# A change to a kernel

A Trainium2 kernel in raw Bass. Each change is traced through the code before it is run; then its result is given, and at the end why.

## The inputs

From the reference program:

~~~python
kernel_name = 'mk_xattn_ffn_d1_seqx_r8_850fe9'
~~~

The reference program's inputs, by name, type and shape:

~~~text
x: float32 [32, 64, 128]
ctx_1024: float32 [32, 64, 128]
mask_BxS2_ff1: float32 [32, 64]
L0_xattn_Wq: float32 [8, 128, 128]
L0_xattn_Wk: float32 [8, 128, 128]
L0_xattn_Wv: float32 [8, 128, 128]
L0_xattn_Wo: float32 [1024, 128]
L0_xattn_W1: float32 [128, 256]
L0_xattn_b1: float32 [256]
L0_xattn_W2: float32 [256, 128]
L0_xattn_b2: float32 [128]
L0_xattn_gamma: float32 [2]
L0_xattn_beta: float32 [2]
L0_ffn_router_w: float32 [16, 128]
L0_ffn_bias: float32 [16]
L0_ffn_gate_w: float32 [16, 128, 128]
L0_ffn_up_w: float32 [16, 128, 128]
L0_ffn_down_w: float32 [16, 128, 128]
L0_ffn_sh_gate_w: float32 [128, 256]
L0_ffn_sh_up_w: float32 [128, 256]
L0_ffn_sh_down_w: float32 [256, 128]
~~~

## The kernel

This version passes the check below. Parts that the changes do not touch are left out, as marked.

~~~python
from contextlib import ExitStack
import concourse.bass as bass
import concourse.mybir as mybir
import numpy as np
F32 = mybir.dt.float32
F32R = mybir.dt.float32r
ALU = mybir.AluOpType
ACT = mybir.ActivationFunctionType
AX = mybir.AxisListType
P = 128
NB, SEQ = 32, 64
T = NB * SEQ
NT = T // P
CH = 4
TPC = NT // CH
CW = T // CH
BPC = NB // CH
NH = 8
HP = NH // 2
NF = 2
NSH = 2
NE = 16
NX = NSH + NE
NG, EPG = 4, 4
TOPK = 4
MARK, TAKEN = 3.0e38, -3.0e38
ROUTE_SCALE = 2.5
BIG = 1.0e30
EPS_IN, EPS_ATTN = 1e-5, 1e-14
SRING = 3
LAG = 4
STEPS = 2 * CH
FEW = 2 * STEPS
def build(nc, x, ctx_in, mask, wq, wk, wv, wo, w1, b1, w2, b2, gamma, beta,
          router_w, bias, gate_w, up_w, down_w, sh_gate, sh_up, sh_down, out):
    es = ExitStack()
    with es:
        es.enter_context(nc.allow_non_contiguous_dma(reason="two small vectors"))
        def sb(name, shape, dt=F32):
            return es.enter_context(nc.sbuf_tensor(name, shape, dt))
        def sem(name):
            return es.enter_context(nc.semaphore(name))
# ... lines 43 to 57 left out
        w_exp = sb("w_exp", [P, NX, 3 * P])
# ... lines 59 to 61 left out
        qk_hi, qk_lo = sb("qk_hi", [P, NH, P], F32R), sb("qk_lo", [P, NH, P], F32R)
        vo_hi, vo_lo = sb("vo_hi", [P, NH * P], F32R), sb("vo_lo", [P, NH * P], F32R)
        xnT_hi, xnT_lo = sb("xnT_hi", [P, CW], F32R), sb("xnT_lo", [P, CW], F32R)
        cT_hi, cT_lo = sb("cT_hi", [P, CW], F32R), sb("cT_lo", [P, CW], F32R)
        cT_m = sb("cT_m", [P, CW + SEQ])
        q_T = sb("q_T", [P, BPC, NH, SEQ])
# ... lines 68 to 88 left out
        rstd_g = [sb(f"rstd_g{i}", [P, TPC]) for i in range(4)]
        xn, x1, ffn_n, xm = cen
        b2_beta = sb("b2_beta", [P, P])
        we_hi = [sb(f"we_hi{i}", [P, 3 * P], F32R) for i in range(2)]
        we_lo = [sb(f"we_lo{i}", [P, 3 * P], F32R) for i in range(2)]
        we_hi += [w[:, 0:3 * P] for w in (xnT_hi, cT_hi)]
        we_lo += [w[:, 0:3 * P] for w in (xnT_lo, cT_lo)]
        comb = [wqk_in[:].rearrange("p a h k -> p (a h k)"), wvo_in[:].rearrange("p a h k -> p (a h k)")]
        wT_flat = wT[:].rearrange("p a h k -> p (a h k)").rearrange("p (n t) -> p n t", t=CW)
        silu, s_u, act = ([wT_flat[:, 2 * a + i, :] for i in range(2)] for a in range(3))
        act_hi = [w[:].rearrange("p h k -> p (h k)")[:, i * CW:(i + 1) * CW] for w in (qk_hi, qk_lo) for i in range(2)]
        act_lo = [w[:, i * CW:(i + 1) * CW] for w in (vo_hi, vo_lo) for i in range(2)]
        comb_dram = nc.dram_tensor("comb_dram", [2, NE, T // 2], F32, kind="Internal").ap()
        BATCH = [(0, NT // 2), (NT // 2, NT // 2)]
        lower = sb("lower", [P, NG, NG])
# ... lines 104 to 123 left out
        bank = [es.enter_context(nc.psum_tensor(f"bank{i}", [P, CW], F32)) for i in range(8)]
# ... lines 125 to 127 left out
        acc = [bank[0], bank[1], bank[2], bank[7]]
        h_bank, u_bank = [bank[3], bank[5]], [bank[4], bank[6]]
# ... lines 130 to 164 left out
        first_full, first_ready = sem("first_full"), sem("first_ready")
        comb_loaded = [[sem(f"comb_loaded{i}{half}") for half in range(2)] for i in range(2)]
        gu_hi_ready, gu_lo_ready = sem("gu_hi_ready"), sem("gu_lo_ready")
        dn_hi_ready, dn_lo_ready = sem("dn_hi_ready"), sem("dn_lo_ready")
        h_full, u_full, down_full = sem("h_full"), sem("u_full"), sem("down_full")
        silu_ready, s_u_ready, weighed_ready = sem("silu_ready"), sem("s_u_ready"), sem("weighed_ready")
        act_hi_ready, act_lo_ready = sem("act_hi_ready"), sem("act_lo_ready")
        acc_copied = [sem(f"acc_copied{i}") for i in range(CH)]
        out_turned, out_ready, stored = sem("out_turned"), sem("out_ready"), sem("stored")
        fold_bank = [bank[6], bank[7], bank[3], bank[4]]
        USES = 2 + NH + 2 * TPC
        per_slot = USES // 3
        assert USES % 3 == 0
        QUERY, VALUE = 2, 2 + NH
        def nth_use(c, k):
            return c * per_slot + (k // 3 + 1)
        FIRST = [(0, 0), (0, 1), (1, 0), (1, 1), (2, 0), (2, 1), (3, 0), (3, 1),
                 (0, 2), (1, 2), (0, 3), (1, 3), (2, 2), (2, 3), (3, 2), (3, 3)]
        DVE_WEIGHS = (3, 5, 7)
        POOL_LOW = (0, 1, 2, 3, 8, 9, 10, 11)
        LATER = [(i, c) for i in range(2) for c in range(CH)]
        def early(j):
            return isinstance(j, int) and j == 0
        def weighted(n):
            return not (isinstance(n, int) and n < FEW and FIRST[n][0] < NSH)
        def weighed_count(n):
            return n + 1 - (sum(not weighted(m) for m in range(n + 1)) if isinstance(n, int) else NSH * CH)
        POSTS = 4
        def post_count(c, k):
            return c * POSTS + k
# ... lines 195 to 223 left out
            def load_half(e, i, half):
                sp.dma_start(comb[i][:, half * (T // 2):(half + 1) * (T // 2)],
                             comb_dram[half, bass.ds(e, 1), :].rearrange("o t -> (o t)").partition_broadcast(P)
                             ).then_inc(comb_loaded[i][half], 16)
# ... lines 228 to 248 left out
        def _(pool):
            def inverse_root(n, c):
                pool.wait_ge(var_ready[n], c + 1)
                if n in (1, 2):
                    pool.tensor_tensor(rstd[n][:], var_eps[n][:], neg_half[:], ALU.pow).then_inc(rstd_step[n], 1)
                    pool.wait_ge(rstd_step[n], c + 1)
                    pool.tensor_scalar(rstd_g[n][:], rstd[n][:], gam[:, n - 1:n], None,
                                       ALU.mult).then_inc(rstd_ready[n], 1)
                else:
                    pool.tensor_tensor(rstd[n][:], var_eps[n][:], neg_half[:], ALU.pow).then_inc(rstd_ready[n], 1)
            def subtract_max(c, p):
                i = (c * TPC + p) % SRING
                pool.wait_ge(max_ready, c * TPC + (p + 1))
                pool.tensor_tensor(sc_m[i][:], sc_m[i][:],
                                   nmax[i][:].rearrange("p (b h) -> p b h", h=HP).unsqueeze(3)
                                   .to_broadcast([P, 2, HP, SEQ]), ALU.add).then_inc(sub_ready, 1)
            def normalise_probs(c, p):
                i = (c * TPC + p) % SRING
                pool.wait_ge(rsum_ready, c * TPC + (p + 1))
                if not (c == 0 and p < 2):
                    pool.wait_ge(t_full, c * TPC + (p - 1))
                pool.tensor_tensor(prob[p % 2][:].rearrange("p h b t -> p b h t"), sc_m[i][:],
                                   rsum[i][:].rearrange("p (b h) -> p b h", h=HP).unsqueeze(3)
                                   .to_broadcast([P, 2, HP, SEQ]), ALU.mult).then_inc(prob_ready, 1)
            def add_b2(c):
                pool.wait_ge(norm_ready[1], c + 1)
                if c:
                    pool.wait_ge(norm_ready[2], c)
                pool.tensor_tensor(x1_b2[:], x1[:], b2_beta[:].unsqueeze(1).to_broadcast([P, TPC, P]),
                                   ALU.add).then_inc(x1_b2_ready, 1)
            def add_beta(c):
                pool.wait_ge(norm_ready[0], c + 1)
                now = x_all[:, c * TPC:(c + 1) * TPC, :]
                pool.tensor_scalar(now, now, bet[:, 1:2], None, ALU.add).then_inc(x_beta_ready, 1)
# ... lines 283 to 298 left out
            pool.wait_ge(ld_vec, 64)
            pool.tensor_scalar(b2_beta[:], b2_row[:], bet[:, 0:1], None, ALU.add).then_inc(b2_beta_ready, 1)
            pool.wait_ge(b2_beta_ready, 1)
            def split_lo(part, e, slot):
                a, b = (0, 2 * P) if part == "gu" else (2 * P, 3 * P)
                hi, lo = (gu_hi_ready, gu_lo_ready) if part == "gu" else (dn_hi_ready, dn_lo_ready)
                pool.wait_ge(hi, e + 1)
                pool.tensor_tensor(we_lo[slot][:, a:b], w_exp[:, bass.ds(e, 1), a:b].rearrange("p e n -> p (e n)"),
                                   we_hi[slot][:, a:b].bitcast(F32), ALU.subtract).then_inc(lo, 1)
            for c in range(CH + 1):
                now, last, before = c < CH, c >= 1, c >= 2
                if last:
# ... lines 311 to 313 left out
                if last and now:
                    add_beta(c - 1)
                if before and now:
                    for part in ("gu", "dn"):
                        split_lo(part, c - 2, c - 2)
                if c == CH:
                    for part in ("gu", "dn"):
                        split_lo(part, 2, 2)
                    add_beta(CH - 1)
                if before and now:
                    inverse_root(3, c - 2)
# ... lines 325 to 337 left out
                normalise_probs(c, 1)
                normalise_probs(c, 2)
                subtract_max(c, 3)
            def weigh(j, k):
                n = j * STEPS + k
                i, c = (FIRST if early(j) else LATER)[k]
                pool.wait_ge(s_u_ready, n + 1)
                pool.wait_ge(act_lo_ready, n - 1)
                half = c // 2
                if early(j):
                    i -= NSH
                    if half and i == 0:
                        pool.wait_ge(first_ready, c - CH // 2 + 1)
                    elif c % 2 == 0:
                        pool.wait_ge(comb_loaded[i][half], 16)
                elif c % 2 == 0:
                    pool.wait_ge(comb_loaded[i][half], (j - 1 if half and i == 0 else j) * 16)
                pool.tensor_tensor(act[k % 2], s_u[k % 2], comb[i][:, c * CW:(c + 1) * CW], ALU.mult
                                   ).then_inc(weighed_ready, 1)
            def experts(j, last):
                for k in range(STEPS):
                    if k == 0:
                        split_lo("gu", j * 2 + 1, 1)
                    if k == 3:
                        split_lo("dn", j * 2, 0)
                    if k == 4 and not last:
                        split_lo("gu", j * 2 + 2, 0)
                    if k == 5:
                        split_lo("dn", j * 2 + 1, 1)
                    if k not in DVE_WEIGHS:
                        weigh(j, k)
            def act_low(k):
                if k:
                    pool.wait_ge(act_lo_ready, k)
                pool.wait_ge(act_hi_ready, k + 1)
                pool.tensor_tensor(act_lo[k % 4], act[k % 2], act_hi[k % 4].bitcast(F32),
                                   ALU.subtract).then_inc(act_lo_ready, 1)
            def mT_low(c):
                pool.wait_ge(mT_hi_ready, c + 1)
                pool.tensor_tensor(mT_lo[:, bass.ts(c, CW)], xm_T[:], mT_hi[:, bass.ts(c, CW)].bitcast(F32),
                                   ALU.subtract).then_inc(mT_lo_ready, 1)
            for part in ("gu", "dn"):
                split_lo(part, 3, 3)
            act_low(0)
            inverse_root(3, CH - 2)
            act_low(1)
            add_b2(CH - 1)
            act_low(2)
            act_low(3)
            weigh(0, 4)
            inverse_root(2, CH - 1)
            weigh(0, 5)
            mT_low(CH - 2)
            inverse_root(3, CH - 1)
            weigh(0, 6)
            weigh(0, 7)
            for k in range(8, 12):
                act_low(k)
            weigh(0, 12)
            weigh(0, 13)
            split_lo("gu", 4, 0)
            weigh(0, 14)
            weigh(0, 15)
            with pool.Fori(2, NX // 2 - 1) as j:
                experts(j, False)
            experts(NX // 2 - 1, True)
        @block.scalar
        def _(a):
            a.dma_start(wqk_in[:, 0], wq.rearrange("h d k -> d h k")).then_inc(ld_wq, 16)
            a.dma_start(wqk_in[:, 1], wk.rearrange("h d k -> d h k")).then_inc(ld_wk, 16)
            def xnT_high(c):
                a.wait_ge(work_full[0], nth_use(c, 0))
                if c:
                    a.wait_ge(work_full[(VALUE - 1) % 3], nth_use(c - 1, VALUE - 1))
                a.copy(xnT_hi[:], work[0][:]).then_inc(xnT_hi_ready, 1)
            def cT_high(c):
                a.wait_ge(work_full[1], nth_use(c, 1))
                if c:
                    a.wait_ge(work_full[(USES - 1) % 3], nth_use(c - 1, USES - 1))
                a.copy(cT_hi[:], work[1][:]).then_inc(cT_hi_ready, 1)
            def query(c, h):
                k = QUERY + h
                a.wait_ge(work_full[k % 3], nth_use(c, k))
                if h == 0 and c:
                    a.wait_ge(sc_full, c * TPC)
                a.copy(q_T[:, :, h, :], work[k % 3][:].rearrange("p (b s) -> p b s", s=SEQ)
                       ).then_inc(work_free[k % 3], 1)
# ... lines 425 to 436 left out
            def spread(c, p):
                a.wait_ge(t_full, c * TPC + (p + 1))
                if not (c == 0 and p < 2):
                    a.wait_ge(av_full, c * TPC + (p - 1))
                for s in range(2):
                    rows = slice(s * SEQ, (s + 1) * SEQ)
                    last = a.copy(prob_T[p % 2][rows, :, s, :],
                                  t_bank[rows, :].rearrange("p (h s) -> p h s", s=SEQ))
                last.then_inc(prob_T_ready, 1)
            def turn_x1(c):
                a.wait_ge(post_full, c * POSTS + 1)
                a.activation(x1_T[:], post_bank[:], ACT.Identity, bias=bet[:, 0:1]).then_inc(post_free, 1)
            def hidden(c, j):
                a.wait_ge(post_full, c * POSTS + (2 + j))
                a.activation(hid[:, j, :], post_bank[:], ACT.Relu,
                             bias=small_T[:, NE + j:NE + j + 1]).then_inc(post_free, 1)
            def xm_high(c):
                a.wait_ge(xm_full, c + 1)
                if c:
                    a.wait_ge(mT_lo_ready, c)
                    a.wait_ge(logits_full, c)
                a.copy(xm_T[:], xm_bank[c][:]).then_inc(xm_T_ready, 1)
                a.wait_ge(xm_T_ready, c + 1)
                a.copy(mT_hi[:, bass.ts(c, CW)], xm_T[:]).then_inc(mT_hi_ready, 1)
            def fold_high(i):
                a.wait_ge(fold_done, i + 1)
                hi, half = (qk_hi, qk_hi, vo_hi, vo_hi)[i], i % 2
                dst = hi[:, half * HP:(half + 1) * HP, :].rearrange("p h d -> p (h d)") if i < 2 else \
                    hi[:, half * CW:(half + 1) * CW]
                a.copy(dst, fold_bank[i][:]).then_inc(fold_hi, 1)
            def router_sigmoid(b):
                t0, tn = BATCH[b]
                a.wait_ge(logits_ready, (t0 + tn) // TPC)
                if b == 0:
                    a.activation(scratch[b].score, logits[:, t0:t0 + tn, :], ACT.Exp, scale=-1.0).then_inc(sigmoid_ready, 1)
                else:
                    a.activation(scratch[b].score, logits[:, t0:t0 + tn, :], ACT.Sigmoid).then_inc(sigmoid_ready, 1)
            def split_hi(part, e, slot):
                a0, b0 = (0, 2 * P) if part == "gu" else (2 * P, 3 * P)
                hi = gu_hi_ready if part == "gu" else dn_hi_ready
                a.copy(we_hi[slot][:, a0:b0],
                       w_exp[:, bass.ds(e, 1), a0:b0].rearrange("p e n -> p (e n)")).then_inc(hi, 1)
            for i in range(3):
                a.wait_ge(w_turned, 2 * i + 1)
                a.copy(wT[:, i, 0:HP, :].rearrange("p h d -> p (h d)"), bank[2 * i][:]).then_inc(wT_done[i], 1)
            for i in range(2):
                fold_high(i)
            for c in range(CH + 1):
# ... lines 485 to 490 left out
                if c == 0:
# ... lines 492 to 494 left out
                    a.wait_ge(small_zero, 1)
                    a.copy(small_T[:, 0:NE + NF], t_bank[:, 0:NE + NF]).then_inc(small_done, 1)
                    a.wait_ge(small_done, 1)
                    a.wait_ge(zero_done, 1)
                if now:
                    query(c, 0)
                    query(c, 1)
                if c == CH:
                    for part in ("gu", "dn"):
                        split_hi(part, 3, 3)
                if last:
                    spread(c - 1, 3)
                if not now:
# ... lines 508 to 536 left out
                if c:
                    if c == 1:
                        a.wait_ge(ld_exp, 6 * 16)
                    for part in ("gu", "dn"):
                        split_hi(part, c - 1, c - 1)
            def gate(j, k):
                n = j * STEPS + k
                a.wait_ge(h_full, n + 1)
                if not (early(j) and k < 2):
                    a.wait_ge(s_u_ready, n - 1)
                a.activation(silu[k % 2], h_bank[k % 2][:], ACT.Silu).then_inc(silu_ready, 1)
            def act_high(j, k):
                n = j * STEPS + k
                if weighted(n):
                    a.wait_ge(weighed_ready, weighed_count(n))
                else:
                    a.wait_ge(s_u_ready, n + 1)
                if not (early(j) and k < 4):
                    a.wait_ge(down_full, n - 3)
                a.copy(act_hi[k % 4], act[k % 2]).then_inc(act_hi_ready, 1)
            def experts(j, last):
                for k in range(STEPS):
                    if k == 0:
                        a.wait_ge(u_full, j * STEPS)
                        split_hi("gu", j * 2 + 1, 1)
                    if k == 3:
                        a.wait_ge(down_full, j * STEPS - 1)
                        split_hi("dn", j * 2, 0)
                    if k == 4 and not last:
                        a.wait_ge(u_full, j * STEPS + CH)
                        split_hi("gu", j * 2 + 2, 0)
                    if k == 5:
                        a.wait_ge(down_full, j * STEPS)
                        split_hi("dn", j * 2 + 1, 1)
                    gate(j, k)
                    act_high(j, k - 1)
            def first_weights(c):
                a.wait_ge(first_full, c - CH // 2 + 1)
                a.copy(comb[0][:, c * CW:(c + 1) * CW], post_bank[:]).then_inc(first_ready, 1)
            gate(0, 0)
            gate(0, 1)
            act_high(0, 0)
            gate(0, 2)
            turn_x1(CH - 1)
            act_high(0, 1)
            gate(0, 3)
            hidden(CH - 1, 0)
            act_high(0, 2)
            hidden(CH - 1, 1)
            gate(0, 4)
            act_high(0, 3)
            gate(0, 5)
            act_high(0, 4)
            xm_high(CH - 2)
            gate(0, 6)
            act_high(0, 5)
            gate(0, 7)
            act_high(0, 6)
            xm_high(CH - 1)
            gate(0, 8)
            router_sigmoid(1)
            act_high(0, 7)
            for k in range(9, 13):
                gate(0, k)
                act_high(0, k - 1)
            gate(0, 13)
            first_weights(CH // 2)
            gate(0, 14)
            first_weights(CH // 2 + 1)
            act_high(0, 12)
            a.wait_ge(u_full, FIRST.index((0, CH - 1)) + 1)
            split_hi("gu", 4, 0)
            gate(0, 15)
            act_high(0, 13)
            act_high(0, 14)
            with a.Fori(2, NX // 2 - 1) as j:
                experts(j, False)
            experts(NX // 2 - 1, True)
            act_high(NX // 2, -1)
            for c in range(0, CH, 2):
                a.wait_ge(down_full, NX * CH - CH + c + 1)
                a.copy(q_flat[:, c * CW:(c + 1) * CW], acc[c][:]).then_inc(acc_copied[c], 1)
        @block.vector
        def _(v):
            def statistics(n, c, src):
                for t in range(TPC):
                    last = v.bn_stats(stat[n][:, t, :], src[:, t, :])
                last.then_inc(stat_ready[n], 1)
                v.wait_ge(stat_ready[n], c + 1)
                for t in range(TPC):
                    last = v.bn_aggr(mean_var[n][:, t, :], stat[n][:, t, :])
                last.then_inc(mean_var_ready[n], 1)
                v.wait_ge(mean_var_ready[n], c + 1)
                v.tensor_scalar(var_eps[n][:], mean_var[n][:, :, 1], EPS_ATTN if n in (1, 2) else EPS_IN, None,
                                ALU.add).then_inc(var_ready[n], 1)
            def normalise(n, c, src):
                v.wait_ge(rstd_ready[n], c + 1)
                by = rstd_g if n in (1, 2) else rstd
                for t in range(TPC):
                    last = v.tensor_scalar(cen[n][:, t, :], src[:, t, :], mean_var[n][:, t, 0:1], by[n][:, t:t + 1],
                                           ALU.subtract, ALU.mult)
                last.then_inc(norm_ready[n], 1)
            def tokens(t, c):
                return t[:, c * TPC:(c + 1) * TPC, :]
            def residual(c):
                normalise(2, c, z)
                v.wait_ge(norm_ready[2], c + 1)
                v.wait_ge(x_beta_ready, c + 1)
                v.tensor_tensor(tokens(x2, c), ffn_n[:], tokens(x_beta, c), ALU.add).then_inc(x2_ready, 1)
                v.wait_ge(x2_ready, c + 1)
            def xnT_low(c):
                v.wait_ge(xnT_hi_ready, c + 1)
                v.tensor_tensor(xnT_lo[:], work[0][:], xnT_hi[:].bitcast(F32), ALU.subtract).then_inc(work_free[0], 1)
# ... lines 650 to 658 left out
            def query(c, h):
                k = QUERY + h
                v.wait_ge(work_full[k % 3], nth_use(c, k))
                v.tensor_copy(q_T[:, :, h, :], work[k % 3][:].rearrange("p (b s) -> p b s", s=SEQ)
                              ).then_inc(work_free[k % 3], 1)
# ... lines 664 to 689 left out
            def add_ffn(c):
                v.wait_ge(post_full, c * POSTS + 4)
                v.wait_ge(x1_b2_ready, c + 1)
                v.tensor_tensor(z[:], post_bank[:].rearrange("p (t d) -> p t d", d=P), x1_b2[:],
                                ALU.add).then_inc(post_free, 1)
                v.wait_ge(post_free, post_count(c, 4))
            def mT_low(c):
                v.wait_ge(mT_hi_ready, c + 1)
                v.tensor_tensor(mT_lo[:, bass.ts(c, CW)], xm_T[:], mT_hi[:, bass.ts(c, CW)].bitcast(F32),
                                ALU.subtract).then_inc(mT_lo_ready, 1)
            def take_logits(c):
                v.wait_ge(logits_full, c + 1)
                v.tensor_copy(logits[:, bass.ts(c, TPC), :],
                              xm_bank[c][:].rearrange("p (t n) -> p t n", n=P)[:, :, 0:NE]).then_inc(logits_ready, 1)
# ... lines 704 to 726 left out
            def by_token(t, b, n):
                t0, tn = BATCH[b]
                return t[:, t0:t0 + tn].unsqueeze(2).to_broadcast([P, tn, n])
            def bias_scores(b):
                r = scratch[b]
                v.wait_ge(sigmoid_ready, b + 1)
                if b == 0:
                    done(v.tensor_scalar(r.m_tmp, r.score, 1.0, None, ALU.add))
                    done(v.reciprocal(r.score, r.m_tmp))
                v.memset(r.choice[:, :, NE:], MARK)
                done(v.tensor_tensor(r.biased, r.score, bias_row[:].unsqueeze(1).to_broadcast([P, r.n, NE]), ALU.add))
            def group_scores(b):
                r = scratch[b]
                s4 = r.biased.rearrange("p t (g n) -> p t g n", n=EPG)
                v.tensor_tensor(r.pair_sum[:, :, :, 0:3], s4[:, :, :, 0:3], s4[:, :, :, 1:4], ALU.add)
                v.tensor_tensor(r.pair_sum[:, :, :, 3:5], s4[:, :, :, 0:2], s4[:, :, :, 2:4], ALU.add)
                done(v.tensor_tensor(r.pair_sum[:, :, :, 5:6], s4[:, :, :, 0:1], s4[:, :, :, 3:4], ALU.add))
                done(v.tensor_reduce(r.g_score, r.pair_sum, AX.X, ALU.max))
            def keep_groups(b):
                r = scratch[b]
                mine = r.g_score.unsqueeze(3).to_broadcast([P, r.n, NG, NG])
                other = r.g_score.unsqueeze(2).to_broadcast([P, r.n, NG, NG])
                before = lower[:].unsqueeze(1).to_broadcast([P, r.n, NG, NG])
                if b == 0:
                    v.wait_ge(const_step, 4)
                v.tensor_tensor(r.gg_a, other, mine, ALU.is_gt)
                done(v.tensor_tensor(r.gg_b, other, mine, ALU.is_equal))
                done(v.tensor_tensor(r.gg_b, r.gg_b, before, ALU.mult))
                done(v.tensor_tensor(r.gg_a, r.gg_a, r.gg_b, ALU.add))
                done(v.tensor_reduce(r.g_rank, r.gg_a, AX.X, ALU.add))
                drop = r.g_rank.unsqueeze(3).to_broadcast([P, r.n, NG, EPG])
                less = r.g_less.unsqueeze(3).to_broadcast([P, r.n, NG, EPG])
                v.tensor_scalar(r.g_less, r.g_rank, 1.5, -1.0, ALU.is_gt, ALU.mult)
                done(v.scalar_tensor_tensor(r.m_tmp.rearrange("p t (g n) -> p t g n", n=EPG), drop, 1.5,
                                            r.biased.rearrange("p t (g n) -> p t g n", n=EPG), ALU.is_lt, ALU.mult))
                done(v.tensor_tensor(r.choice[:, :, 0:NE].rearrange("p t (g n) -> p t g n", n=EPG),
                                     r.m_tmp.rearrange("p t (g n) -> p t g n", n=EPG), less, ALU.add))
# ... lines 764 to 773 left out
            def combine(b):
                r = scratch[b]
                t0, tn = BATCH[b]
                total = w_sum[:, t0:t0 + tn]
                done(v.scalar_tensor_tensor(r.kept_score, r.taken[:, :, 0:NE], TAKEN, r.score,
                                            ALU.is_equal, ALU.mult))
                done(v.tensor_reduce(total, r.kept_score, AX.X, ALU.add))
                done(v.tensor_scalar(total, total, 1e-20, None, ALU.add))
                done(v.reciprocal(w_inv[:, t0:t0 + tn], total))
                v.scalar_tensor_tensor(comb_w[:, b].rearrange("p e t -> p t e"), r.kept_score, ROUTE_SCALE, by_token(w_inv, b, NE),
                                       ALU.mult, ALU.mult).then_inc(route_done, 1)
            def take_combine(b):
                rows = BATCH[b][1] * NE
                v.wait_ge(comb_turned, b + 1)
                v.tensor_copy(comb_T[0:rows, b, :], comb_bank[b][0:rows, 0:P]).then_inc(comb_T_ready, 1)
# ... lines 789 to 851 left out
            def gate_up(j, k):
                n = j * STEPS + k
                v.wait_ge(silu_ready, n + 1)
                v.wait_ge(u_full, n + 1)
                if not weighted(n):
                    if k >= 2:
                        v.wait_ge(act_lo_ready, n - 1)
                    v.tensor_tensor(act[k % 2], u_bank[k % 2][:], silu[k % 2], ALU.mult).then_inc(s_u_ready, 1)
                    return
                if weighted(n - 2):
                    v.wait_ge(weighed_ready, weighed_count(n - 2))
                v.tensor_tensor(s_u[k % 2], u_bank[k % 2][:], silu[k % 2], ALU.mult).then_inc(s_u_ready, 1)
            def act_low(j, k):
                n = j * STEPS + k
                if early(j) and k - 1 in POOL_LOW:
                    v.wait_ge(act_lo_ready, k)
                v.wait_ge(act_hi_ready, n + 1)
                v.tensor_tensor(act_lo[k % 4], act[k % 2], act_hi[k % 4].bitcast(F32),
                                ALU.subtract).then_inc(act_lo_ready, 1)
            def weigh(j, k):
                n = j * STEPS + k
                i, c = LATER[k]
                v.wait_ge(s_u_ready, n + 1)
                v.tensor_tensor(act[k % 2], s_u[k % 2], comb[i][:, c * CW:(c + 1) * CW],
                                ALU.mult).then_inc(weighed_ready, 1)
            gate_up(0, 0)
            take_combine(0)
# ... lines 879 to 881 left out
            gate_up(0, 2)
            normalise(3, CH - 2, tokens(x2, CH - 2))
            gate_up(0, 3)
            gate_up(0, 4)
            add_ffn(CH - 1)
            statistics(2, CH - 1, z)
            gate_up(0, 5)
            act_low(0, 4)
            residual(CH - 1)
            statistics(3, CH - 1, tokens(x2, CH - 1))
            gate_up(0, 6)
            normalise(3, CH - 1, tokens(x2, CH - 1))
            take_logits(CH - 2)
            act_low(0, 5)
            gate_up(0, 7)
            act_low(0, 6)
            gate_up(0, 8)
            take_logits(CH - 1)
            mT_low(CH - 1)
            bias_scores(1)
            group_scores(1)
            act_low(0, 7)
            gate_up(0, 9)
            keep_groups(1)
            gate_up(0, 10)
            keep_experts(1)
            gate_up(0, 11)
            combine(1)
            take_combine(1)
            gate_up(0, 12)
            gate_up(0, 13)
            gate_up(0, 14)
            act_low(0, 12)
            gate_up(0, 15)
            act_low(0, 13)
            act_low(0, 14)
            with v.Fori(2, NX // 2) as j:
                for k in range(STEPS):
                    gate_up(j, k)
                    act_low(j, k - 1)
                    if k in DVE_WEIGHS:
                        weigh(j, k)
            act_low(NX // 2, -1)
            for c in range(1, CH, 2):
                v.wait_ge(down_full, NX * CH - CH + c + 1)
                v.tensor_copy(q_flat[:, c * CW:(c + 1) * CW], acc[c][:]).then_inc(acc_copied[c], 1)
            for c in range(CH):
                v.wait_ge(out_turned, c + 1)
# ... lines 930 to 932 left out
        def _(pe):
            def three(dst, w_hi, w_lo, m_hi, m_lo, start, stop):
                pe.matmul(dst, w_hi, m_hi, start=start, stop=False)
                pe.matmul(dst, w_hi, m_lo, start=False, stop=False)
                return pe.matmul(dst, w_lo, m_hi, start=False, stop=stop)
# ... lines 938 to 973 left out
            def three_moving(dst, w_hi, w_lo, m_hi, m_lo):
                return three(dst, w_hi, w_lo, m_hi, m_lo, True, True)
# ... lines 976 to 997 left out
            def attend(c, p):
                pe.wait_ge(prob_T_ready, c * TPC + (p + 1))
                for j in range(2):
                    k = VALUE + 2 * p + j
                    pe.wait_ge(work_free[k % 3], nth_use(c, k))
                if not (c == 0 and p == 0):
                    pe.wait_ge(y_ready, c * TPC + p)
                for h in range(NH):
                    last = pe.matmul(av_bank[:, 0:P], prob_T[p % 2][:, h, :, :].rearrange("p b s -> p (b s)"),
                                     v_o[p % 2][:, h, :], start=(h == 0), stop=(h == NH - 1))
                last.then_inc(av_full, 1)
            def post_bank_for(c, k):
                pe.wait_ge(post_free, post_count(c, k))
            def turn_x1(c):
                pe.wait_ge(norm_ready[1], c + 1)
                if 0 < c < CH - 1:
                    pe.wait_ge(logits_ready, c)
                if c == CH - 1:
                    post_bank_for(c, 0)
                for t in range(TPC):
                    last = pe.transpose(post_bank[:, t * P:(t + 1) * P], x1[:, t, :], ident[:])
                last.then_inc(post_full, 1)
# ... lines 1020 to 1126 left out
            def turn_combine(b):
                t0, tn = BATCH[b]
                pe.wait_ge(route_done, b + 1)
                if b == 0:
                    pe.wait_ge(work_free[2], nth_use(CH - 1, USES - 1))
                else:
                    pe.wait_ge(logits_ready, CH)
                pe.transpose(comb_bank[b][0:tn * NE, 0:P], comb_w[:, b].rearrange("p e t -> p (e t)"),
                             ident[:]).then_inc(comb_turned, 1)
            def first_weights(c):
                for t in range(TPC):
                    row = c * TPC + t - BATCH[1][0]
                    last = pe.matmul(post_bank[:, t * P:(t + 1) * P], ident[:, row:row + 1].to_broadcast([P, P]),
                                     comb_T[:, 1, :], start=True, stop=True)
                last.then_inc(first_full, 1)
            def up(j, k):
                n = j * STEPS + k
                i, c = (FIRST if early(j) else LATER)[k]
                if c == 0:
                    pe.wait_ge(gu_lo_ready, j * 2 + (i + 1))
                if early(j) and i == 0:
                    pe.wait_ge(mT_lo_ready, c + 1)
                cols = slice(c * CW, (c + 1) * CW)
                if not (early(j) and k < 2):
                    pe.wait_ge(silu_ready, n - 1)
                three(h_bank[k % 2][:], we_hi[i][:, 0:P], we_lo[i][:, 0:P], mT_hi[:, cols], mT_lo[:, cols],
                      True, True).then_inc(h_full, 1)
                if not (early(j) and k < 2):
                    pe.wait_ge(s_u_ready, n - 1)
                three(u_bank[k % 2][:], we_hi[i][:, P:2 * P], we_lo[i][:, P:2 * P], mT_hi[:, cols], mT_lo[:, cols],
                      True, True).then_inc(u_full, 1)
            def down(j, k, stop=False):
                n = j * STEPS + k
                if isinstance(j, int) and n < FEW:
                    i, c = FIRST[n]
                    pe.wait_ge(dn_lo_ready, i + 1)
                else:
                    i, c = LATER[k]
                    if c == 0:
                        pe.wait_ge(dn_lo_ready, j * 2 + (i + 1) - (2 if k < 0 else 0))
                pe.wait_ge(act_lo_ready, n + 1)
                start = isinstance(j, int) and n < FEW and i == 0
                three(acc[c][:], we_hi[i][:, 2 * P:], we_lo[i][:, 2 * P:], act_hi[k % 4], act_lo[k % 4],
                      start, stop).then_inc(down_full, 1)
            up(0, 0)
            attend(CH - 1, TPC - 1)
            turn_combine(0)
# ... lines 1174 to 1229 left out
_INS = ['x', 'ctx_1024', 'mask_BxS2_ff1', 'L0_xattn_Wq', 'L0_xattn_Wk', 'L0_xattn_Wv', 'L0_xattn_Wo', 'L0_xattn_W1',
# ... lines 1231 to 1233 left out
def kernel(**inputs):
# ... lines 1235 to 1238 left out
    for name in _INS:
        a = np.ascontiguousarray(inputs[name])
        arrays[f"in_{name}"] = a
        args.append(nc.dram_tensor(f"in_{name}", a.shape, mybir.dt.from_np(a.dtype), kind="ExternalInput").ap())
    args.append(nc.dram_tensor("out_x", (NB, SEQ, P), F32, kind="ExternalOutput").ap())
# ... lines 1244 to 1247 left out
~~~

## The check

Each version is built for the chip and then run in the instruction-level simulator with its race detector on. The run must end, and the outputs must be finite and agree with the reference within bounds. A version can fail by a data race, a semaphore race, a deadlock, NaN or inf, wrong values, a read of memory that it has not written, or a refusal by the build. The simulator fills memory that was never written with NaN and refuses most reads of bytes that still belong to an earlier tile.

## Change 1, to the kernel above

~~~diff
--- before.py
+++ after.py
@@ -89,15 +89,16 @@
         rstd_g = [sb(f"rstd_g{i}", [P, TPC]) for i in range(4)]
         xn, x1, ffn_n, xm = cen
         b2_beta = sb("b2_beta", [P, P])
-        we_hi = [sb(f"we_hi{i}", [P, 3 * P], F32R) for i in range(2)]
-        we_lo = [sb(f"we_lo{i}", [P, 3 * P], F32R) for i in range(2)]
-        we_hi += [w[:, 0:3 * P] for w in (xnT_hi, cT_hi)]
-        we_lo += [w[:, 0:3 * P] for w in (xnT_lo, cT_lo)]
+        we_hi = [sb(f"we_hi{i}", [P, 2 * P], F32R) for i in range(2)]
+        we_lo = [sb(f"we_lo{i}", [P, 2 * P], F32R) for i in range(2)]
+        we_hi += [w[:, 0:2 * P] for w in (xnT_hi, cT_hi)]
+        we_lo += [w[:, 0:2 * P] for w in (xnT_lo, cT_lo)]
         comb = [wqk_in[:].rearrange("p a h k -> p (a h k)"), wvo_in[:].rearrange("p a h k -> p (a h k)")]
         wT_flat = wT[:].rearrange("p a h k -> p (a h k)").rearrange("p (n t) -> p n t", t=CW)
         silu, s_u, act = ([wT_flat[:, 2 * a + i, :] for i in range(2)] for a in range(3))
-        act_hi = [w[:].rearrange("p h k -> p (h k)")[:, i * CW:(i + 1) * CW] for w in (qk_hi, qk_lo) for i in range(2)]
-        act_lo = [w[:, i * CW:(i + 1) * CW] for w in (vo_hi, vo_lo) for i in range(2)]
+        spare = q_T[:].rearrange("p b h s -> p (b h s)")
+        act += [spare[:, i * CW:(i + 1) * CW] for i in range(CH, CH + 2)]
+        we_dn = [sb(f"we_dn{i}", [P, P]) for i in range(4)]
         comb_dram = nc.dram_tensor("comb_dram", [2, NE, T // 2], F32, kind="Internal").ap()
         BATCH = [(0, NT // 2), (NT // 2, NT // 2)]
         lower = sb("lower", [P, NG, NG])
@@ -165,10 +166,9 @@
         first_full, first_ready = sem("first_full"), sem("first_ready")
         comb_loaded = [[sem(f"comb_loaded{i}{half}") for half in range(2)] for i in range(2)]
         gu_hi_ready, gu_lo_ready = sem("gu_hi_ready"), sem("gu_lo_ready")
-        dn_hi_ready, dn_lo_ready = sem("dn_hi_ready"), sem("dn_lo_ready")
+        dn_ready = sem("dn_ready")
         h_full, u_full, down_full = sem("h_full"), sem("u_full"), sem("down_full")
         silu_ready, s_u_ready, weighed_ready = sem("silu_ready"), sem("s_u_ready"), sem("weighed_ready")
-        act_hi_ready, act_lo_ready = sem("act_hi_ready"), sem("act_lo_ready")
         acc_copied = [sem(f"acc_copied{i}") for i in range(CH)]
         out_turned, out_ready, stored = sem("out_turned"), sem("out_ready"), sem("stored")
         fold_bank = [bank[6], bank[7], bank[3], bank[4]]
@@ -180,8 +180,6 @@
             return c * per_slot + (k // 3 + 1)
         FIRST = [(0, 0), (0, 1), (1, 0), (1, 1), (2, 0), (2, 1), (3, 0), (3, 1),
                  (0, 2), (1, 2), (0, 3), (1, 3), (2, 2), (2, 3), (3, 2), (3, 3)]
-        DVE_WEIGHS = (3, 5, 7)
-        POOL_LOW = (0, 1, 2, 3, 8, 9, 10, 11)
         LATER = [(i, c) for i in range(2) for c in range(CH)]
         def early(j):
             return isinstance(j, int) and j == 0
@@ -299,12 +297,11 @@
             pool.wait_ge(ld_vec, 64)
             pool.tensor_scalar(b2_beta[:], b2_row[:], bet[:, 0:1], None, ALU.add).then_inc(b2_beta_ready, 1)
             pool.wait_ge(b2_beta_ready, 1)
-            def split_lo(part, e, slot):
-                a, b = (0, 2 * P) if part == "gu" else (2 * P, 3 * P)
-                hi, lo = (gu_hi_ready, gu_lo_ready) if part == "gu" else (dn_hi_ready, dn_lo_ready)
-                pool.wait_ge(hi, e + 1)
-                pool.tensor_tensor(we_lo[slot][:, a:b], w_exp[:, bass.ds(e, 1), a:b].rearrange("p e n -> p (e n)"),
-                                   we_hi[slot][:, a:b].bitcast(F32), ALU.subtract).then_inc(lo, 1)
+            def split_lo(e, slot):
+                pool.wait_ge(gu_hi_ready, e + 1)
+                pool.tensor_tensor(we_lo[slot][:, 0:2 * P],
+                                   w_exp[:, bass.ds(e, 1), 0:2 * P].rearrange("p e n -> p (e n)"),
+                                   we_hi[slot][:, 0:2 * P].bitcast(F32), ALU.subtract).then_inc(gu_lo_ready, 1)
             for c in range(CH + 1):
                 now, last, before = c < CH, c >= 1, c >= 2
                 if last:
@@ -314,11 +311,9 @@
                 if last and now:
                     add_beta(c - 1)
                 if before and now:
-                    for part in ("gu", "dn"):
-                        split_lo(part, c - 2, c - 2)
+                    split_lo(c - 2, c - 2)
                 if c == CH:
-                    for part in ("gu", "dn"):
-                        split_lo(part, 2, 2)
+                    split_lo(2, 2)
                     add_beta(CH - 1)
                 if before and now:
                     inverse_root(3, c - 2)
@@ -338,69 +333,42 @@
                 normalise_probs(c, 1)
                 normalise_probs(c, 2)
                 subtract_max(c, 3)
-            def weigh(j, k):
-                n = j * STEPS + k
-                i, c = (FIRST if early(j) else LATER)[k]
-                pool.wait_ge(s_u_ready, n + 1)
-                pool.wait_ge(act_lo_ready, n - 1)
+            def weigh(k):
+                i, c = FIRST[k]
+                pool.wait_ge(s_u_ready, k + 1)
+                if k >= 4:
+                    pool.wait_ge(down_full, k - 3)
                 half = c // 2
-                if early(j):
-                    i -= NSH
-                    if half and i == 0:
-                        pool.wait_ge(first_ready, c - CH // 2 + 1)
-                    elif c % 2 == 0:
-                        pool.wait_ge(comb_loaded[i][half], 16)
+                i -= NSH
+                if half and i == 0:
+                    pool.wait_ge(first_ready, c - CH // 2 + 1)
                 elif c % 2 == 0:
-                    pool.wait_ge(comb_loaded[i][half], (j - 1 if half and i == 0 else j) * 16)
-                pool.tensor_tensor(act[k % 2], s_u[k % 2], comb[i][:, c * CW:(c + 1) * CW], ALU.mult
+                    pool.wait_ge(comb_loaded[i][half], 16)
+                pool.tensor_tensor(act[k % 4], s_u[k % 2], comb[i][:, c * CW:(c + 1) * CW], ALU.mult
                                    ).then_inc(weighed_ready, 1)
-            def experts(j, last):
-                for k in range(STEPS):
-                    if k == 0:
-                        split_lo("gu", j * 2 + 1, 1)
-                    if k == 3:
-                        split_lo("dn", j * 2, 0)
-                    if k == 4 and not last:
-                        split_lo("gu", j * 2 + 2, 0)
-                    if k == 5:
-                        split_lo("dn", j * 2 + 1, 1)
-                    if k not in DVE_WEIGHS:
-                        weigh(j, k)
-            def act_low(k):
-                if k:
-                    pool.wait_ge(act_lo_ready, k)
-                pool.wait_ge(act_hi_ready, k + 1)
-                pool.tensor_tensor(act_lo[k % 4], act[k % 2], act_hi[k % 4].bitcast(F32),
-                                   ALU.subtract).then_inc(act_lo_ready, 1)
             def mT_low(c):
                 pool.wait_ge(mT_hi_ready, c + 1)
                 pool.tensor_tensor(mT_lo[:, bass.ts(c, CW)], xm_T[:], mT_hi[:, bass.ts(c, CW)].bitcast(F32),
                                    ALU.subtract).then_inc(mT_lo_ready, 1)
-            for part in ("gu", "dn"):
-                split_lo(part, 3, 3)
-            act_low(0)
+            split_lo(3, 3)
             inverse_root(3, CH - 2)
-            act_low(1)
             add_b2(CH - 1)
-            act_low(2)
-            act_low(3)
-            weigh(0, 4)
+            weigh(4)
             inverse_root(2, CH - 1)
-            weigh(0, 5)
+            weigh(5)
             mT_low(CH - 2)
             inverse_root(3, CH - 1)
-            weigh(0, 6)
-            weigh(0, 7)
-            for k in range(8, 12):
-                act_low(k)
-            weigh(0, 12)
-            weigh(0, 13)
-            split_lo("gu", 4, 0)
-            weigh(0, 14)
-            weigh(0, 15)
+            weigh(6)
+            weigh(7)
+            weigh(12)
+            weigh(13)
+            split_lo(4, 0)
+            weigh(14)
+            weigh(15)
             with pool.Fori(2, NX // 2 - 1) as j:
-                experts(j, False)
-            experts(NX // 2 - 1, True)
+                split_lo(j * 2 + 1, 1)
+                split_lo(j * 2 + 2, 0)
+            split_lo(NX - 1, 1)
         @block.scalar
         def _(a):
             a.dma_start(wqk_in[:, 0], wq.rearrange("h d k -> d h k")).then_inc(ld_wq, 16)
@@ -471,11 +439,11 @@
                     a.activation(scratch[b].score, logits[:, t0:t0 + tn, :], ACT.Exp, scale=-1.0).then_inc(sigmoid_ready, 1)
                 else:
                     a.activation(scratch[b].score, logits[:, t0:t0 + tn, :], ACT.Sigmoid).then_inc(sigmoid_ready, 1)
-            def split_hi(part, e, slot):
-                a0, b0 = (0, 2 * P) if part == "gu" else (2 * P, 3 * P)
-                hi = gu_hi_ready if part == "gu" else dn_hi_ready
-                a.copy(we_hi[slot][:, a0:b0],
-                       w_exp[:, bass.ds(e, 1), a0:b0].rearrange("p e n -> p (e n)")).then_inc(hi, 1)
+            def split_hi(e, slot):
+                a.copy(we_hi[slot][:, 0:2 * P],
+                       w_exp[:, bass.ds(e, 1), 0:2 * P].rearrange("p e n -> p (e n)")).then_inc(gu_hi_ready, 1)
+            def hold_down(e, slot):
+                a.copy(we_dn[slot][:], w_exp[:, bass.ds(e, 1), 2 * P:].rearrange("p e n -> p (e n)")).then_inc(dn_ready, 1)
             for i in range(3):
                 a.wait_ge(w_turned, 2 * i + 1)
                 a.copy(wT[:, i, 0:HP, :].rearrange("p h d -> p (h d)"), bank[2 * i][:]).then_inc(wT_done[i], 1)
@@ -500,8 +468,8 @@
                     query(c, 0)
                     query(c, 1)
                 if c == CH:
-                    for part in ("gu", "dn"):
-                        split_hi(part, 3, 3)
+                    split_hi(3, 3)
+                    hold_down(3, 3)
                 if last:
                     spread(c - 1, 3)
                 if not now:
@@ -537,82 +505,59 @@
                 if c:
                     if c == 1:
                         a.wait_ge(ld_exp, 6 * 16)
-                    for part in ("gu", "dn"):
-                        split_hi(part, c - 1, c - 1)
+                    split_hi(c - 1, c - 1)
+                    hold_down(c - 1, c - 1)
             def gate(j, k):
                 n = j * STEPS + k
                 a.wait_ge(h_full, n + 1)
                 if not (early(j) and k < 2):
                     a.wait_ge(s_u_ready, n - 1)
                 a.activation(silu[k % 2], h_bank[k % 2][:], ACT.Silu).then_inc(silu_ready, 1)
-            def act_high(j, k):
-                n = j * STEPS + k
-                if weighted(n):
-                    a.wait_ge(weighed_ready, weighed_count(n))
-                else:
-                    a.wait_ge(s_u_ready, n + 1)
-                if not (early(j) and k < 4):
-                    a.wait_ge(down_full, n - 3)
-                a.copy(act_hi[k % 4], act[k % 2]).then_inc(act_hi_ready, 1)
             def experts(j, last):
                 for k in range(STEPS):
                     if k == 0:
                         a.wait_ge(u_full, j * STEPS)
-                        split_hi("gu", j * 2 + 1, 1)
+                        split_hi(j * 2 + 1, 1)
                     if k == 3:
                         a.wait_ge(down_full, j * STEPS - 1)
-                        split_hi("dn", j * 2, 0)
+                        hold_down(j * 2 + 1, 1)
                     if k == 4 and not last:
                         a.wait_ge(u_full, j * STEPS + CH)
-                        split_hi("gu", j * 2 + 2, 0)
-                    if k == 5:
-                        a.wait_ge(down_full, j * STEPS)
-                        split_hi("dn", j * 2 + 1, 1)
+                        split_hi(j * 2 + 2, 0)
                     gate(j, k)
-                    act_high(j, k - 1)
+                    if k == 7 and not last:
+                        a.wait_ge(down_full, j * STEPS + CH)
+                        hold_down(j * 2 + 2, 0)
             def first_weights(c):
                 a.wait_ge(first_full, c - CH // 2 + 1)
                 a.copy(comb[0][:, c * CW:(c + 1) * CW], post_bank[:]).then_inc(first_ready, 1)
-            gate(0, 0)
-            gate(0, 1)
-            act_high(0, 0)
-            gate(0, 2)
+            for k in range(3):
+                gate(0, k)
             turn_x1(CH - 1)
-            act_high(0, 1)
             gate(0, 3)
             hidden(CH - 1, 0)
-            act_high(0, 2)
             hidden(CH - 1, 1)
             gate(0, 4)
-            act_high(0, 3)
             gate(0, 5)
-            act_high(0, 4)
             xm_high(CH - 2)
             gate(0, 6)
-            act_high(0, 5)
             gate(0, 7)
-            act_high(0, 6)
             xm_high(CH - 1)
             gate(0, 8)
             router_sigmoid(1)
-            act_high(0, 7)
-            for k in range(9, 13):
+            for k in range(9, 14):
                 gate(0, k)
-                act_high(0, k - 1)
-            gate(0, 13)
             first_weights(CH // 2)
             gate(0, 14)
             first_weights(CH // 2 + 1)
-            act_high(0, 12)
             a.wait_ge(u_full, FIRST.index((0, CH - 1)) + 1)
-            split_hi("gu", 4, 0)
+            split_hi(4, 0)
             gate(0, 15)
-            act_high(0, 13)
-            act_high(0, 14)
+            a.wait_ge(down_full, FIRST.index((0, CH - 1)) + 1)
+            hold_down(4, 0)
             with a.Fori(2, NX // 2 - 1) as j:
                 experts(j, False)
             experts(NX // 2 - 1, True)
-            act_high(NX // 2, -1)
             for c in range(0, CH, 2):
                 a.wait_ge(down_full, NX * CH - CH + c + 1)
                 a.copy(q_flat[:, c * CW:(c + 1) * CW], acc[c][:]).then_inc(acc_copied[c], 1)
@@ -854,25 +799,23 @@
                 v.wait_ge(silu_ready, n + 1)
                 v.wait_ge(u_full, n + 1)
                 if not weighted(n):
-                    if k >= 2:
-                        v.wait_ge(act_lo_ready, n - 1)
-                    v.tensor_tensor(act[k % 2], u_bank[k % 2][:], silu[k % 2], ALU.mult).then_inc(s_u_ready, 1)
+                    if k >= 4:
+                        v.wait_ge(down_full, n - 3)
+                    v.tensor_tensor(act[k % 4], u_bank[k % 2][:], silu[k % 2], ALU.mult).then_inc(s_u_ready, 1)
                     return
                 if weighted(n - 2):
                     v.wait_ge(weighed_ready, weighed_count(n - 2))
                 v.tensor_tensor(s_u[k % 2], u_bank[k % 2][:], silu[k % 2], ALU.mult).then_inc(s_u_ready, 1)
-            def act_low(j, k):
-                n = j * STEPS + k
-                if early(j) and k - 1 in POOL_LOW:
-                    v.wait_ge(act_lo_ready, k)
-                v.wait_ge(act_hi_ready, n + 1)
-                v.tensor_tensor(act_lo[k % 4], act[k % 2], act_hi[k % 4].bitcast(F32),
-                                ALU.subtract).then_inc(act_lo_ready, 1)
             def weigh(j, k):
                 n = j * STEPS + k
                 i, c = LATER[k]
                 v.wait_ge(s_u_ready, n + 1)
-                v.tensor_tensor(act[k % 2], s_u[k % 2], comb[i][:, c * CW:(c + 1) * CW],
+                v.wait_ge(down_full, n - 3)
+                v.wait_ge(weighed_ready, weighed_count(n - 1))
+                half = c // 2
+                if c % 2 == 0:
+                    v.wait_ge(comb_loaded[i][half], (j - 1 if half and i == 0 else j) * 16)
+                v.tensor_tensor(act[k % 4], s_u[k % 2], comb[i][:, c * CW:(c + 1) * CW],
                                 ALU.mult).then_inc(weighed_ready, 1)
             gate_up(0, 0)
             take_combine(0)
@@ -882,25 +825,21 @@
             gate_up(0, 2)
             normalise(3, CH - 2, tokens(x2, CH - 2))
             gate_up(0, 3)
-            gate_up(0, 4)
             add_ffn(CH - 1)
             statistics(2, CH - 1, z)
+            gate_up(0, 4)
             gate_up(0, 5)
-            act_low(0, 4)
             residual(CH - 1)
             statistics(3, CH - 1, tokens(x2, CH - 1))
             gate_up(0, 6)
             normalise(3, CH - 1, tokens(x2, CH - 1))
             take_logits(CH - 2)
-            act_low(0, 5)
             gate_up(0, 7)
-            act_low(0, 6)
             gate_up(0, 8)
             take_logits(CH - 1)
             mT_low(CH - 1)
             bias_scores(1)
             group_scores(1)
-            act_low(0, 7)
             gate_up(0, 9)
             keep_groups(1)
             gate_up(0, 10)
@@ -908,20 +847,12 @@
             gate_up(0, 11)
             combine(1)
             take_combine(1)
-            gate_up(0, 12)
-            gate_up(0, 13)
-            gate_up(0, 14)
-            act_low(0, 12)
-            gate_up(0, 15)
-            act_low(0, 13)
-            act_low(0, 14)
+            for k in range(12, 16):
+                gate_up(0, k)
             with v.Fori(2, NX // 2) as j:
                 for k in range(STEPS):
                     gate_up(j, k)
-                    act_low(j, k - 1)
-                    if k in DVE_WEIGHS:
-                        weigh(j, k)
-            act_low(NX // 2, -1)
+                    weigh(j, k)
             for c in range(1, CH, 2):
                 v.wait_ge(down_full, NX * CH - CH + c + 1)
                 v.tensor_copy(q_flat[:, c * CW:(c + 1) * CW], acc[c][:]).then_inc(acc_copied[c], 1)
@@ -1159,15 +1090,17 @@
                 n = j * STEPS + k
                 if isinstance(j, int) and n < FEW:
                     i, c = FIRST[n]
-                    pe.wait_ge(dn_lo_ready, i + 1)
+                    pe.wait_ge(dn_ready, i + 1)
                 else:
                     i, c = LATER[k]
                     if c == 0:
-                        pe.wait_ge(dn_lo_ready, j * 2 + (i + 1) - (2 if k < 0 else 0))
-                pe.wait_ge(act_lo_ready, n + 1)
+                        pe.wait_ge(dn_ready, j * 2 + (i + 1) - (2 if k < 0 else 0))
+                if weighted(n):
+                    pe.wait_ge(weighed_ready, weighed_count(n))
+                else:
+                    pe.wait_ge(s_u_ready, n + 1)
                 start = isinstance(j, int) and n < FEW and i == 0
-                three(acc[c][:], we_hi[i][:, 2 * P:], we_lo[i][:, 2 * P:], act_hi[k % 4], act_lo[k % 4],
-                      start, stop).then_inc(down_full, 1)
+                pe.matmul(acc[c][:], we_dn[i][:], act[k % 4], start=start, stop=stop).then_inc(down_full, 1)
             up(0, 0)
             attend(CH - 1, TPC - 1)
             turn_combine(0)
~~~

### Trace

**Step 1. The hunks in order.**
- Buffers: `we_hi`/`we_lo` shrink from `3 * P` to `2 * P` columns. `act` gains two slices of `q_T`. `act_hi`/`act_lo` go. `we_dn` is added: four fp32 `[P, P]`.
- Semaphores: `dn_hi_ready`, `dn_lo_ready`, `act_hi_ready`, `act_lo_ready` go; `dn_ready` is added.
- Constants `DVE_WEIGHS` and `POOL_LOW` go.
- Pool: `split_lo` covers gate/up only. `weigh(k)` is first phase only, on `act[k % 4]`. `act_low` goes. The loop becomes two `split_lo` calls.
- Scalar: `split_hi` covers gate/up only, `hold_down` copies into `we_dn`, `act_high` goes, and waits before the copies are rearranged.
- Vector: `gate_up` writes `act[k % 4]`, `weigh` runs for every `k` of the loop with new waits, and `gate_up(0, 4)` moves after `add_ffn` and `statistics`.
- PE: `down` is one fp32 matmul waiting on `dn_ready` and `weighed_ready`/`s_u_ready`.

**Step 2. Space and views.** Removed: four own tiles (`we_hi0/1`, `we_lo0/1`) lose 128 columns each, 4 × 512 = 2048 bytes. Added: `we_dn`, 4 × 512 = 2048 bytes. The sum is unchanged. `q_T` holds 8 × 8 × 64 = 4096 columns, so slices 4 and 5 are columns 2048 to 3071, inside the tensor. `silu, s_u, act = (...)` yields lists, so `act +=` is legal.

**Step 3. Operand legality in `down`.** `we_dn[i][:]` is `[128, 128]` fp32 and `act[k % 4]` is `[128, 512]` fp32, both in SBUF. The output `acc[c]` is 512 fp32, exactly one 2 KiB bank. The Trainium skill on the tensor engine gives 128×512 as the moving maximum for all dtypes. `start` is still true only for expert 0 on each `c`: n = 0, 1, 8, 10, one per bank. Accumulation flags are sound.

**Step 4. Can `act[2]` overwrite queries still in use?** `gate_up(0, 2)` writes `q_T` slice 4 after `v.wait_ge(u_full, 3)`. The score matmuls of chunk 3 feed the probabilities that `attend(CH - 1, TPC - 1)` consumes, and that call is issued between `up(0, 0)` and the later `up`s. The tensor page states that matmuls complete in program order, so `u_full` at 3 implies all scores have read `q_T`. At the tail, scalar and vector write `q_flat` slices 0 to 3, which do not meet slices 4 and 5. The vector's later output copy follows `down_full` ≥ 72 (c = 3), the whole count of downs. No overlap on the printed lines.

**Step 5. First phase, act ring.** For k = 4, pool waits `down_full` ≥ 1, so down 0, reader of `act[0]`, is done. For k = 8 (unweighted), vector waits `down_full` ≥ 5, so down 4 is done. For k = 15, pool waits 12, down 11. Each write follows the previous reader of its slot. `down` waits `weighed_count(n)`: n = 4 gives 1, n = 7 gives 4, n = 12 gives 5, n = 15 gives 8. Pool weighs 4, 5, 6, 7, 12, 13, 14, 15, matching.

**Step 6. Loop weighing on vector.** At j = 2, k = 0, n = 16: `down_full` ≥ 13 and `weighed_count(15)` = 8, reached by pool. Next, n = 17 waits 9, the vector's own previous increment. `comb_loaded[0][0]` waits 32, the `[0][1]` half waits 16, and `[1][*]` waits 32: the same formula pool used. The expert loads themselves (SP side) are partly left out.

**Step 7. Gate/up weights.** Before the loops, experts 0 to 4 give `gu_lo_ready` = 5. `up` at j = 2 waits 5 for slot 0 and 6 for slot 1. Pool does experts 5 to 16 in the loop for j = 2..7, then 17, which makes 18 in all. Scalar writes slot 1 after `u_full` ≥ 8j (all ups of j − 1) and slot 0 after 8j + 4. Both cover the last reader, and the `gu_hi_ready` chain puts the `we_lo` write behind them. Closed.

**Step 8. Down weights, slot 0.** `hold_down(4, 0)` follows `down_full` ≥ `FIRST.index((0, 3)) + 1` = 11; expert 0's downs are n = 0, 1, 8, 10, so all are finished. In the loop, `hold_down(j * 2 + 2, 0)` follows `down_full` ≥ 8j + 4, and slot 0's readers in trip j are n = 8j .. 8j + 3. The count is exact.

**Step 9. Down weights, slot 1.** In trip j, scalar does
`a.wait_ge(down_full, j * STEPS - 1)` then `hold_down(j * 2 + 1, 1)`.
The previous contents are expert 2j − 1, read by `LATER` entries 4..7 of trip j − 1, that is n = 8j − 4 .. 8j − 1. The last reader, n = 8j − 1, raises `down_full` to 8j. The wait stops at 8j − 1. For j = 2, the old contents are expert 1, read at n = 2, 3, 9, 11, and 15 covers them. For j = 3, readers are n = 20..23, the wait is 23, and down 23 raises the count to 24. For j = 8, readers are 60..63, the wait is 63, and 64 is needed. In the old code the wait of `j * STEPS - 1` guarded slot 0 and slot 1 had `j * STEPS`; the latter wait is deleted.

**Step 10. Does anything else order down n = 8j − 1 before that copy?** Scalar has passed `gate(j, 2)`, which needs `h_full` ≥ 8j + 3 and `s_u_ready` ≥ 8j + 1. The vector's path to `s_u_ready` 8j + 1 includes `weigh(j - 1, 7)`, which needs only `down_full` ≥ 8j − 4. So the question is whether PE issues down(8j − 1) before `up(j, 2)`. The PE loop is left out. Printed lines bear on it: `LAG = 4`, and `down` corrects `dn_ready` by `(2 if k < 0 else 0)` under `c == 0`. Among negative k, `LATER[k]` has c = 0 at k = −4, so the correction has an effect only if the down lags its up by at least four steps. With that lag, step 2 holds down(j, −2), n = 8j − 2, and down(j, −1) belongs to step 3, beyond `up(j, 2)`. Then `h_full` proves nothing about it.

**Step 11. What the overlap does.** When `down_full` reaches 23 (j = 3), down 23 is still to come, with `we_dn[1]` as its stationary operand, while scalar may rewrite all of `we_dn[1]` with expert 7. No semaphore separates the read and the write. If the copy lands first, chunk 3 of expert 5 also gets expert 7's weights; the race exists on either timing.

**Step 12. Remaining places.** `gate_up(0, 4)` after `add_ffn(CH - 1)` would block only if PE put `up(0, 6)` before `ffn_down`; `ffn_down` is left out, and the scalar side runs both `hidden` calls before `gate(0, 4)`, so nothing printed shows a cycle. `dn_ready` has one incrementing engine in expert order, and `down(j, -4)` waits 2j, which is expert 2j − 1: right.

**Step 13. Weighing.** Allocation, operands, the act ring, slot 0 and gate/up weights hold. The slot 1 wait is one short of its last reader from j = 3 onward, and the one thing that could save it, a shorter PE lag, is contradicted by the printed correction for k = −4. The forecast is an unordered write and read of `we_dn[1]`, reported as a data race before any output comparison.

Verdict before the run: it fails with a data race (chance of passing: 10 in 100).

### Result

The version failed with a data race.

~~~text
RaceCondition: Single-core race (core 0)
WRITE(we_dn1) without proper synchronization with prior op READ(we_dn1) which is PE instruction #875, but this WRITE is only synchronized with PE instructions through #868.
Prior Instruction I-3033 :  PE Matmult wait:S[weighed_ready]>=R[PE_tmp_3030] out=[dt.float32@bank7_set:[[512, 128], [1, 512]]] in=[dt.float32@q_T_set+2560:[[4096, 128], [1, 512]], dt.float32@we_dn1_set:[[128, 128], [1, 128]]] start_tensor_calc=False stop_tensor_calc=False tile_size=(128, 128) tile_position=(0, 0)  update:S[down_full]++1
Current Instruction I-817 : ACT TensorCopy out=[dt.float32@we_dn1_set:[[128, 128], [1, 128]]] in=[dt.float32@w_exp_set:R[Activation_tmp_822][[6912, 128], [1, 128]]]  update:S[dn_ready]++1
~~~

## Trying a fix

Step 9 found it: ACT I-817 is `hold_down(j * 2 + 1, 1)`, writing `we_dn1`, synchronized through PE #868. PE #875, reading `q_T_set+2560` (`act[3]`) into `bank7` (`acc[3]`), is down 8j - 1. The repair must wait for 8j, best at k = 5, where the passing kernel had it.

~~~diff
--- before.py
+++ after.py
@@ -519,6 +519,6 @@
                         a.wait_ge(u_full, j * STEPS)
                         split_hi(j * 2 + 1, 1)
-                    if k == 3:
-                        a.wait_ge(down_full, j * STEPS - 1)
+                    if k == 5:
+                        a.wait_ge(down_full, j * STEPS)
                         hold_down(j * 2 + 1, 1)
                     if k == 4 and not last:
~~~

A count of 8j includes the last reader of slot 1, so the copy is ordered behind it. The next reader waits for `dn_ready` at 2j + 2 and, with the lag of step 10, comes in the next trip; slot 0 is still refilled later, at k = 7, so the count stays in expert order. The passing kernel had the same wait at k = 5, so a deadlock is unlikely. The left-out loads of `comb` could hide a second fault. Chance of passing: 85 in 100.

The patched version passed the check.

The run confirms that the patched version passes in the simulator, without the race or a deadlock; it was not run on a chip. The patch cures the fault. It gives up the earlier refill at k = 3. Waiting for 8j there would likely do too, but that rests on the left-out PE loop. "comes in the next trip" fails for j = 8, where no trip follows: that reader comes after the loop.

## Why change 1 failed

The deciding rule comes from the code's counts: down n raises `down_full` to n + 1, so a copy over a slot whose last reader is n must wait for n + 1, unless another wait already orders it behind that read. Before the change, `a.wait_ge(down_full, j * STEPS)` protected slot 1, and `j * STEPS - 1` guarded slot 0. The Trainium skill's architecture overview calls engines independent and unsynchronised access to the same memory a real hazard, so a chip could multiply by expert 2j + 1's weights instead (not run).

The trace in hindsight. Step 9 decided it, by setting the wait of 8j − 1 beside the last reader, which raises the count to 8j; its counts for j = 2, 3 and 8 hold.

Step 10 inferred the PE lag from `LAG = 4` and the `k < 0` correction, since the PE loop is left out. The message supports that inference: had the last down come before `up(j, 2)`, the `h_full` wait of `gate(j, 2)` would have ordered #875 before the copy. The gap from #868 to #875 alone would be the same for longer lags.

Step 12's doubt about `ffn_down` rested on left-out lines; the patched version keeps that order and shows no deadlock there in the simulator.

To carry over. When a buffer's copy is moved to an earlier point and takes over a wait that guarded another slot, recount the wait against the last reader of the slot now written, in a steady-state trip as well as the first.
